# A change to a kernel

A Trainium2 kernel in Tile for eight cores. Each change is traced through the code before it is run; then its result is given, and at the end why.

## The inputs

From the reference program:

~~~python
kernel_name = 'mk_seq_postln_d1_jaxref_r4_0ffbc5'
_drawn_inputs = setup_float32
def setup_float32(seed: int=0):
    np.random.seed(seed)
    _w = jnp.asarray
    def _L0_attn_setup():
        import math
        import jax, jax.numpy as jnp
        import numpy as np
        NUM_HEAD = 16
        EMB = 512
        HEAD_DIM = EMB // NUM_HEAD
        B, T = (2, 512)
        def get_slopes(n):
            start = 2 ** (-2 ** (-(math.log2(n) - 3)))
            return np.array([start * start ** i for i in range(n)], dtype=np.float32)
        key = jax.random.key(0)
        ks = jax.random.split(key, 5)
        x = jax.random.normal(ks[0], (B, T, EMB), jnp.float32)
        def w(k, scale=0.02):
            return jax.random.normal(k, (EMB, EMB), jnp.float32) * scale
        return {'x': x, 'Wq': w(ks[1]), 'bq': jnp.zeros((EMB,), jnp.float32), 'Wk': w(ks[2]), 'bk': jnp.zeros((EMB,), jnp.float32), 'Wv': w(ks[3]), 'bv': jnp.zeros((EMB,), jnp.float32), 'Wo': w(ks[4], scale=0.02 / math.sqrt(24)), 'bo': jnp.zeros((EMB,), jnp.float32)}
    _L0_attn_in = _L0_attn_setup()
    def _L0_ffn_setup():
        import jax, jax.numpy as jnp
        import numpy as np
        D_MODEL = 512
        D_FF = 2048
        N_EXPERTS = 4
        B, S = (2, 512)
        key = jax.random.key(0)
        ks = jax.random.split(key, 6)
        scale = 0.02
        return {'hidden_states': jax.random.normal(ks[0], (B, S, D_MODEL), dtype=jnp.float32), 'Wr': jax.random.normal(ks[1], (D_MODEL, N_EXPERTS), dtype=jnp.float32) * scale, 'br': jnp.zeros((N_EXPERTS,), dtype=jnp.float32), 'Wg': jax.random.normal(ks[2], (N_EXPERTS, D_MODEL, D_FF), dtype=jnp.float32) * scale, 'Wu': jax.random.normal(ks[3], (N_EXPERTS, D_MODEL, D_FF), dtype=jnp.float32) * scale, 'Wd': jax.random.normal(ks[4], (N_EXPERTS, D_FF, D_MODEL), dtype=jnp.float32) * scale}
    _L0_ffn_in = _L0_ffn_setup()
    _d = {'L0_attn_x': _L0_attn_in['x'], 'L0_attn_Wq': _L0_attn_in['Wq'], 'L0_attn_bq': _L0_attn_in['bq'], 'L0_attn_Wk': _L0_attn_in['Wk'], 'L0_attn_bk': _L0_attn_in['bk'], 'L0_attn_Wv': _L0_attn_in['Wv'], 'L0_attn_bv': _L0_attn_in['bv'], 'L0_attn_Wo': _L0_attn_in['Wo'], 'L0_attn_bo': _L0_attn_in['bo'], 'L0_ffn_Wr': _L0_ffn_in['Wr'], 'L0_ffn_br': _L0_ffn_in['br'], 'L0_ffn_Wg': _L0_ffn_in['Wg'], 'L0_ffn_Wu': _L0_ffn_in['Wu'], 'L0_ffn_Wd': _L0_ffn_in['Wd']}
    _x0 = _d['L0_attn_x']
    _d['L0_attn_x'] = jax.random.normal(jax.random.fold_in(jax.random.key(0), 1), (4, 512, 512), dtype=_x0.dtype)
    del _x0
    return _d
def setup_float32(seed=0):
    import zlib
    import numpy as np
    out = dict(_drawn_inputs(seed))
    spreads = {'L0_attn_bq': (0.0, 0.8),
     'L0_attn_bk': (0.0, 0.8),
     'L0_attn_bv': (0.0, 0.8),
     'L0_attn_bo': (0.0, 0.1),
     'L0_ffn_br': (0.0, 0.394)}
    factors = {'L0_attn_Wq': 8.0, 'L0_attn_Wk': 8.0, 'L0_attn_Wv': 4.601, 'L0_attn_Wo': 3.733}
    for name, (base, spread) in spreads.items():
        noise = np.random.default_rng([zlib.crc32(name.encode()), seed]).standard_normal(out[name].shape)
        drawn = base * np.exp(spread * noise) if base else spread * noise
        out[name] = jnp.asarray(drawn.astype(out[name].dtype))
    for name, factor in factors.items():
        out[name] = (out[name] * factor).astype(out[name].dtype)
    return out
def setup_inputs():
    return {k: jnp.asarray(v).astype(jnp.bfloat16) for k, v in setup_float32(0).items()}
~~~

## The kernel

This version passes the check below.

~~~python
import math
import numpy as np
import ml_dtypes
import concourse.bass as bass
from concourse import mybir
from concourse.libnrt import (
    PhysicalAddress,
    get_dma_mask_from_physical,
    logical_to_physical_core_id,
)
from concourse.kernels.custom_comms.operand import DstId, remote_transfer
BF = mybir.dt.bfloat16
F32 = mybir.dt.float32
I32 = mybir.dt.int32
I16 = mybir.dt.int16
ALU = mybir.AluOpType
ACTF = mybir.ActivationFunctionType
AX = mybir.AxisListType
NEG = -1e30
SLOPES = np.array([2.0 ** (-0.5 * (h + 1)) for h in range(16)], dtype=np.float32)
def input_shard_spec():
    return {
        "L0_attn_x": (("core_a", "core_b"), None, None),
        "L0_ffn_Wg": (None, None, "hbm"),
        "L0_ffn_Wu": (None, None, "hbm"),
        "L0_ffn_Wd": (None, "hbm", None),
    }
def _tile_of(c, t):
    return c if t == 0 else 3 - c
def _consts():
    base = np.zeros((2, 128, 768), np.float32)
    kaug = np.zeros((2, 128, 512), np.float32)
    p = np.arange(128)
    cm = np.zeros((2, 128, 256), np.float32)
    for c in range(2):
        order = [c, 1 - c, 3 - c, 2 + c]
        kpos = np.concatenate([t * 128 + p for t in order])
        for t, off, nk in ((0, 0, 256), (1, 256, 512)):
            q = _tile_of(c, t) * 128 + p
            k = kpos[:nk]
            base[c, :, off : off + nk] = np.where(
                k[None, :] <= q[:, None], (k[None, :] - 511).astype(np.float32), NEG
            )
        m = 511 - kpos
        hi = (m // 16) * 16
        lo = m % 16
        ma = np.zeros(512)
        mb = np.zeros(512)
        if c == 0:
            ma[128:256] = NEG
        else:
            mb[384:512] = NEG
        for j in range(4):
            for r, v in enumerate((hi, lo, np.ones(512), ma, mb)):
                kaug[c, 32 * j + r] = v
    qaug = np.zeros((4, 2, 128), np.float32)
    for t in range(2):
        for j in range(4):
            qaug[:, t, 32 * j : 32 * j + 5] = (-1.0, -1.0, 0.0, 1.0 - t, 1.0 * t)
    tri = (p[:, None] < p[None, :]).astype(np.float32)
    cst = np.concatenate([tri, np.ones((128, 128)), NEG * (p[:, None] > p[None, :])], axis=1)
    qaug = np.tile(qaug.reshape(1, 1024), (128, 1))
    fc = np.zeros((128, 64), np.float32)
    fc[:, 0:8] = np.tile([4.0, 3.0, 2.0, 1.0], 2)
    fc[:, 16:24] = np.tile([1.0, -1.0, 1.0, -1.0], 2)
    fc[:, 32:40] = np.tile([0.0, 511.0, 512.0, 1023.0], 2)
    fc[:, 48] = -0.5
    for g in range(4):
        fc[:, 49 + g] = 1.0 / (math.sqrt(32.0) * SLOPES[4 * g + p // 32])
    iota = np.tile(np.arange(1024, dtype=np.int16)[None, :], (128, 1))
    b = ml_dtypes.bfloat16
    return base, kaug.astype(b), cst.astype(b), qaug.astype(b), fc, iota
def _phys(arm, r):
    return logical_to_physical_core_id(arm.logical - arm.logical % 8 + r, arm.node_id_4, trn_type="TRN2")
def _send(tcc, arm, jobs):
    transfers = []
    for r, mask, sem, src, dst in jobs:
        ph = _phys(arm, r)
        pa = PhysicalAddress.from_phys(ph)
        m = get_dma_mask_from_physical(arm.pa.phys, ph) & mask
        transfers.append(
            remote_transfer(
                dst_ids=[DstId(rid=pa.rid, pnc=pa.pnc)],
                dma_engine_mask=m,
                remote_sem=sem.sem,
                src=src,
                dst=dst,
            )
        )
    tcc.remote_dma_fused(transfers)
def kernel(tc, ins, outs):
    nc = tc.nc
    out = outs[0]
    x = ins["L0_attn_x"]
    Pool = mybir.EngineType.Pool
    ALL8 = [list(range(8))]
    d = {k.replace("L0_attn_", "").replace("L0_ffn_", ""): v for k, v in ins.items()}
    base_np, kaug_np, cst_np, qaug_np, fc_np, iota_np = _consts()
    base_d = nc.inline_tensor(base_np, name="c_base")
    kaug_d = nc.inline_tensor(kaug_np, name="c_kaug")
    ident_d = nc.inline_tensor(np.eye(128).astype(ml_dtypes.bfloat16), name="c_ident")
    cst_d = nc.inline_tensor(cst_np, name="c_cst")
    qaug_d = nc.inline_tensor(qaug_np, name="c_qaug")
    fc_d = nc.inline_tensor(fc_np, name="c_fc")
    iota_d = nc.inline_tensor(iota_np, name="c_iota")
    with tc.sbuf_pool(name="sb", bufs=1) as sb, tc.sbuf_pool(name="wk", bufs=2) as wk, tc.psum_pool(
        name="ps", bufs=1
    ) as ps, tc.manual_schedule(engines={mybir.EngineType.PE, mybir.EngineType.Activation, mybir.EngineType.DVE}):
        def S(shape, dt, name, tag=None):
            return sb.tile(shape, dt, name=name, tag=tag or name)
        rings = {}
        for tag, n in (("s", 2), ("t", 4), ("o", 2)):
            rings[tag] = [ps.tile([128, 512], F32, name=f"bank_{tag}{i}", tag=f"bank_{tag}{i}") for i in range(n)]
        def P(tag, dt=F32):
            bank = rings[tag].pop(0)
            rings[tag].append(bank)
            return bank if dt == F32 else bank[:].bitcast(BF)
        ident_t = S([128, 128], BF, "ident")
        nc.scalar.dma_start(out=ident_t[:], in_=ident_d[:, :])
        ident = ident_t[:]
        fcs = S([128, 64], F32, "fcs")
        nc.scalar.dma_start(out=fcs[:], in_=fc_d[:, :])
        wkk = S([128, 4, 512], BF, "wkk")
        nc.scalar.dma_start(out=wkk[:], in_=d["Wk"].rearrange("(k p) n -> p k n", p=128))
        c = nc.sync.partition_id() % 2
        xs = S([128, 4, 512], BF, "xs")
        for i, tl in enumerate((c, 1 - c, 3 - c, c + 2)):
            nc.sync.dma_start(out=xs[:, i, :], in_=x[0, bass.ds(tl * 128, 128), :])
        wq = S([128, 4, 512], BF, "wq")
        nc.sync.dma_start(out=wq[:], in_=d["Wq"].rearrange("(k p) n -> p k n", p=128))
        base = S([128, 768], F32, "base")
        nc.sync.dma_start(out=base[:], in_=base_d[bass.ds(c, 1), :, :].rearrange("o p n -> (o p) n"))
        bqk = S([128, 2, 4], BF, "bqk")
        nc.gpsimd.dma_start(out=bqk[:, 0, :], in_=d["bq"].rearrange("(g p) -> p g", p=128))
        nc.gpsimd.dma_start(out=bqk[:, 1, :], in_=d["bk"].rearrange("(g p) -> p g", p=128))
        brow = S([1, 1028], BF, "brow")
        nc.gpsimd.dma_start(out=brow[0:1, 0:512], in_=d["bv"].rearrange("(o n) -> o n", o=1))
        wv = S([128, 4, 512], BF, "wv")
        nc.sync.dma_start(out=wv[:], in_=d["Wv"].rearrange("(k p) n -> p k n", p=128))
        kaug = S([128, 512], BF, "kaug")
        nc.sync.dma_start(out=kaug[:], in_=kaug_d[bass.ds(c, 1), :, :].rearrange("o p n -> (o p) n"))
        cst = S([128, 384], BF, "cst")
        nc.sync.dma_start(out=cst[:], in_=cst_d[:, :])
        qaugm = [S([128, 2, 128], BF, f"qaugm{g}") for g in range(4)]
        for g in range(4):
            nc.gpsimd.dma_start(out=qaugm[g][:].rearrange("p t n -> p (t n)"), in_=qaug_d[:, 256 * g : 256 * g + 256])
        nc.gpsimd.dma_start(out=brow[0:1, 512:1024], in_=d["bo"].rearrange("(o n) -> o n", o=1))
        nc.gpsimd.dma_start(out=brow[0:1, 1024:1028], in_=d["br"].rearrange("(o n) -> o n", o=1))
        wr = S([128, 4, 4], BF, "wr")
        nc.gpsimd.dma_start(out=wr[:], in_=d["Wr"].rearrange("(k p) n -> p k n", p=128))
        wo = S([128, 4, 512], BF, "wo")
        nc.sync.dma_start(out=wo[:], in_=d["Wo"].rearrange("(k p) n -> p k n", p=128))
        iota = S([128, 1024], I16, "iota")
        nc.sync.dma_start(out=iota[:], in_=iota_d[:, :])
        wg, wu, wd = [], [], []
        for e in range(4):
            wgu = S([128, 2, 4, 1024], BF, f"wgu{e}")
            wg.append(wgu[:, 0])
            wu.append(wgu[:, 1])
            wd.append(S([128, 8, 512], BF, f"wd{e}"))
        for r in range(2):
            for hf in range(2):
                for e in (2 * r, 2 * r + 1):
                    for w, src in ((wg[e], d["Wg"]), (wu[e], d["Wu"])):
                        nc.sync.dma_start(
                            out=w[:, :, 512 * hf : 512 * hf + 512],
                            in_=src[e, :, 512 * hf : 512 * hf + 512].rearrange("(k p) n -> p k n", p=128),
                        )
            for e in (2 * r, 2 * r + 1):
                nc.sync.dma_start(out=wd[e][:], in_=d["Wd"][e].rearrange("(f p) n -> p f n", p=128))
        tri = cst[:, 0:128]
        ones = cst[:, 128:256]
        msk = cst[:, 256:384]
        one_row = cst[0:1, 128:256]
        bf32 = S([128, 2, 4], F32, "bf32")
        nc.gpsimd.tensor_tensor(out=bf32[:, 0, :], in0=bqk[:, 0, :], in1=fcs[:, 49:53], op=ALU.mult)
        nc.gpsimd.tensor_copy(out=bf32[:, 1, :], in_=bqk[:, 1, :])
        V = S([128, 4, 16, 33], BF, "V")
        nc.vector.memset(V[:, :, :, 32:33], 1.0)
        xT = S([128, 4, 512], BF, "xT")
        for k in range(4):
            pt = P("o", BF)
            for i in range(4):
                nc.tensor.transpose(pt[:, 128 * i : 128 * i + 128], xs[:, i, 128 * k : 128 * k + 128], ident)
            if k % 2 == 0:
                nc.scalar.copy(out=xT[:, k, :], in_=pt[:, 0:512])
            else:
                nc.vector.tensor_copy(out=xT[:, k, :], in_=pt[:, 0:512])
        QT = [S([128, 256], BF, f"QT{g}") for g in range(4)]
        KT = [S([128, 512], BF, f"KT{g}") for g in range(4)]
        xo = xT[:].rearrange("p k (a n) -> p k a n", n=128)
        def kproj(g):
            pk = P("t")
            for k in range(4):
                nc.tensor.matmul(
                    pk[:], lhsT=wkk[:, k, 128 * g : 128 * g + 128], rhs=xT[:, k, :], start=k == 0, stop=k == 3
                )
            nc.scalar.activation(
                out=KT[g][:], in_=pk[:], func=ACTF.Identity, bias=bf32[:, 1, g : g + 1], scale=1.0
            )
        def qproj(g):
            pq = P("t")
            for k in range(4):
                nc.tensor.matmul(
                    pq[:, 0:256].rearrange("p (a n) -> p a n", n=128),
                    lhsT=wq[:, k, 128 * g : 128 * g + 128],
                    rhs=xo[:, k, 0:4:2, :],
                    start=k == 0,
                    stop=k == 3,
                )
            nc.vector.tensor_scalar(
                out=QT[g][:], in0=pq[:, 0:256], scalar1=fcs[:, 49 + g : 50 + g], scalar2=bf32[:, 0, g : g + 1],
                op0=ALU.mult, op1=ALU.add,
            )
        def vproj(i):
            pv = P("o")
            for k in range(4):
                nc.tensor.matmul(
                    pv[:], lhsT=xT[:, k, 128 * i : 128 * i + 128], rhs=wv[:, k, :], start=k == 0, stop=False
                )
            nc.tensor.matmul(pv[:], lhsT=one_row, rhs=brow[0:1, 0:512], start=False, stop=True)
            nc.scalar.copy(out=V[:, i, :, 0:32], in_=pv[:].rearrange("p (h e) -> p h e", e=32))
        def smax(g, j, t):
            n, o = ((256, 0), (512, 256))[t]
            r = slice(32 * j, 32 * j + 32)
            pa = P("s")
            nc.tensor.matmul(
                pa[:, 0:n], lhsT=QT[g][r, 128 * t : 128 * t + 128], rhs=KT[g][r, 0:n], start=True, stop=True
            )
            junk = wk.tile([128, 512], BF, name="junk", tag="junk", bufs=1)
            nc.vector.tensor_tensor_reduce(
                out=junk[:, 0:n], in0=pa[:, 0:n], in1=base[:, o : o + n], scale=-1.0,
                scalar=3e38, op0=ALU.add, op1=ALU.min, accum_out=qaugm[g][:, t, 32 * j + 2 : 32 * j + 3],
            )
        qa = [None] * 4
        def augT(g):
            pt = P("o", BF)
            for t in range(2):
                nc.tensor.transpose(pt[:, 128 * t : 128 * t + 128], qaugm[g][:, t, :], ident)
            qa[g] = S([128, 256], BF, f"qa{g}")
            nc.scalar.copy(out=qa[g][:], in_=pt[:, 0:256])
        EX = {}
        def expo(g, u):
            banks = [P("t") for _ in range(4)]
            for b2 in range(2):
                bl = 2 * u + b2
                kb = slice(128 * bl, 128 * bl + 128)
                w = 256 if u == 0 else 128
                qs = slice(256 - w, 256)
                for src, lh in ((QT[g], KT[g]), (qa[g], kaug)):
                    for j in range(4):
                        r = slice(32 * j, 32 * j + 32)
                        nc.tensor.matmul(
                            banks[j][:, w * b2 : w * b2 + w], lhsT=lh[r, kb], rhs=src[r, qs],
                            start=(b2 == 0 and lh is not kaug), stop=False,
                        )
            for j in range(4):
                nc.tensor.matmul(banks[j][:, 0:128], lhsT=ident, rhs=msk, start=False, stop=True)
            for j in range(4):
                n = 512 if u == 0 else 256
                e = wk.tile([128, n], BF, name=f"e{u}", tag=f"e{u}", bufs=8)
                nc.scalar.activation(out=e[:], in_=banks[j][:, 0:n], func=ACTF.Exp, scale=float(SLOPES[4 * g + j]))
                EX[g, u, j] = e
        OT = S([128, 4, 2, 128], BF, "OT")
        def pv(g):
            po = P("o")
            pov = po[:, 0:264].rearrange("p (t j e) -> p t j e", t=2, e=33)
            for j in range(4):
                h = 4 * g + j
                e0, e1 = EX.pop((g, 0, j)), EX.pop((g, 1, j))
                for n, (lh, bl) in enumerate(((e0[:, 0:128], 0), (e0[:, 256:384], 1))):
                    nc.tensor.matmul(pov[:, 0, j, :], lhsT=lh, rhs=V[:, bl, h, :], start=n == 0, stop=n == 1)
                for n, (lh, bl) in enumerate(
                    ((e0[:, 128:256], 0), (e0[:, 384:512], 1), (e1[:, 0:128], 2), (e1[:, 128:256], 3))
                ):
                    nc.tensor.matmul(pov[:, 1, j, :], lhsT=lh, rhs=V[:, bl, h, :], start=n == 0, stop=n == 3)
            rec = wk.tile([128, 2, 4, 1], F32, name="rec", tag="rec")
            nc.vector.reciprocal(out=rec[:], in_=pov[:, :, :, 32:33])
            on = wk.tile([128, 2, 4, 32], BF, name="on", tag="on")
            nc.vector.tensor_tensor(
                out=on[:], in0=pov[:, :, :, 0:32], in1=rec[:].to_broadcast([128, 2, 4, 32]), op=ALU.mult
            )
            pt = P("o", BF)
            for t in range(2):
                nc.tensor.transpose(
                    pt[:, 128 * t : 128 * t + 128], on[:, t].rearrange("p j e -> p (j e)"), ident
                )
            nc.scalar.copy(out=OT[:, g].rearrange("p t n -> p (t n)"), in_=pt[:, 0:256])
        pw = {}
        def wo_part(gs, last=False):
            for t in range(2):
                if t not in pw:
                    pw[t] = P("s")
                    nc.tensor.matmul(pw[t][:], lhsT=one_row, rhs=brow[0:1, 512:1024], start=True, stop=False)
                    nc.tensor.matmul(pw[t][:], lhsT=ident, rhs=xs[:, 2 * t, :], start=False, stop=False)
                for g in gs:
                    nc.tensor.matmul(
                        pw[t][:], lhsT=OT[:, g, t, :], rhs=wo[:, g, :], start=False, stop=last and g == gs[-1]
                    )
        def inter(g, *others):
            units = [lambda j=j, t=t: smax(g, j, t) for j in range(4) for t in range(2)]
            n = len(others)
            for i, u in enumerate(units):
                u()
                for k in range(n * i // 8, n * (i + 1) // 8):
                    others[k]()
        L = lambda f, *a: (lambda: f(*a))
        kproj(0)
        qproj(0)
        inter(0, L(kproj, 1), L(qproj, 1), L(vproj, 0), L(vproj, 1), L(vproj, 2))
        inter(1, L(kproj, 2), L(qproj, 2), L(augT, 0), L(expo, 0, 0), L(vproj, 3), L(expo, 0, 1))
        inter(2, L(kproj, 3), L(qproj, 3), L(pv, 0), L(augT, 1), L(expo, 1, 0), L(expo, 1, 1))
        inter(3, L(pv, 1), L(augT, 2), L(expo, 2, 0), L(expo, 2, 1))
        augT(3)
        wo_part([0, 1])
        expo(3, 0)
        pv(2)
        expo(3, 1)
        wo_part([2])
        pv(3)
        wo_part([3], True)
        def lstats(r, nm):
            st = wk.tile([128, 6], F32, name="st", tag="st")
            mv = wk.tile([128, 2], F32, name="mv", tag="mv")
            rs = wk.tile([128, 2], F32, name="rs", tag="rs")
            nc.vector.bn_stats(out=st[:], in_=r)
            nc.vector.bn_aggr(out=mv[:], in_=st[:])
            nc.vector.tensor_scalar(out=rs[:, 1:2], in0=mv[:, 1:2], scalar1=1e-5, scalar2=None, op0=ALU.add)
            nc.gpsimd.tensor_tensor(out=rs[:, 0:1], in0=rs[:, 1:2], in1=fcs[:, 48:49], op=ALU.pow)
            return mv, rs
        def lapply(dst, r, mv, rs):
            nc.vector.tensor_scalar(
                out=dst, in0=r, scalar1=mv[:, 0:1], scalar2=rs[:, 0:1], op0=ALU.subtract, op1=ALU.mult
            )
        x1 = S([128, 2, 512], BF, "x1")
        stats = [lstats(pw[t][:], "a") for t in range(2)]
        for t in range(2):
            lapply(x1[:, t, :], pw[t][:], *stats[t])
        XO = S([128, 2, 512], BF, "XO")
        with tc.collective(replica_groups=ALL8, shared_outs=[XO[:]], sems=1, alternate_barrier_sems=True) as cc:
            for arm in tc.SwitchCoreId([Pool], n=512):
                rank = arm.logical % 8
                _send(cc, arm, [(rank ^ 1, 0xFFFF, cc.sems[0], x1[:], XO[:])])
            cc.wait_inc(cc.sems[0], 16, acquire=[XO[:]])
        lg = S([128, 4, 4], F32, "lg")
        mx = S([128, 4, 1], F32, "mx")
        sc = S([128, 4, 4], F32, "sc")
        sm = S([128, 4, 1], F32, "sm")
        oh = S([128, 4, 4], F32, "oh")
        ohs = S([128, 4, 4], BF, "ohs")
        pos = S([128, 4, 4], F32, "pos")
        ps_ = S([128, 4, 1], F32, "ps_")
        ex = S([128, 2, 4], F32, "ex")
        tw = S([128, 2, 1], F32, "tw")
        cnt = S([1, 4], I32, "cnt")
        cntf = S([1, 4], F32, "cntf")
        Pm = [S([128, 4, 512], BF, f"Pm{r}") for r in range(2)]
        f24 = lambda o: fcs[:, o : o + 8].rearrange("p (i e) -> p i e", e=4)
        def route(hh, X):
            w = slice(2 * hh, 2 * hh + 2)
            XT = S([128, 8, 128], BF, f"XT{hh}", "wq" if hh == 0 else None)
            pt = P("t", BF)
            for k in range(4):
                for i in range(2):
                    q = 2 * k + i
                    nc.tensor.transpose(pt[:, 128 * q : 128 * q + 128], X[:, i, 128 * k : 128 * k + 128], ident)
            XTf = XT[:].rearrange("p q n -> p (q n)")
            nc.scalar.copy(out=XTf[:, 0:512], in_=pt[:, 0:512])
            nc.vector.tensor_copy(out=XTf[:, 512:1024], in_=pt[:, 512:1024])
            pl = P("o")
            for i in range(2):
                nc.tensor.matmul(
                    pl[:, 4 * i : 4 * i + 4], lhsT=one_row, rhs=brow[0:1, 1024:1028], start=True, stop=False
                )
                for k in range(4):
                    nc.tensor.matmul(
                        pl[:, 4 * i : 4 * i + 4], lhsT=XT[:, 2 * k + i, :], rhs=wr[:, k, :],
                        start=False, stop=k == 3,
                    )
            plv = pl[:, 0:8].rearrange("p (i e) -> p i e", e=4)
            nc.vector.tensor_copy(out=lg[:, w], in_=plv)
            nc.vector.tensor_reduce(out=mx[:, w], in_=lg[:, w], axis=AX.X, op=ALU.max)
            nc.vector.tensor_tensor(
                out=sc[:, w], in0=lg[:, w], in1=mx[:, w].to_broadcast([128, 2, 4]), op=ALU.is_equal
            )
            nc.vector.tensor_tensor(out=sc[:, w], in0=sc[:, w], in1=f24(0), op=ALU.mult)
            nc.vector.tensor_reduce(out=sm[:, w], in_=sc[:, w], axis=AX.X, op=ALU.max)
            nc.vector.tensor_tensor(
                out=oh[:, w], in0=sc[:, w], in1=sm[:, w].to_broadcast([128, 2, 4]), op=ALU.is_equal
            )
            nc.vector.tensor_tensor(out=ohs[:, w], in0=oh[:, w], in1=f24(16), op=ALU.mult)
            pr = P("o")
            if hh == 1:
                for i in range(4):
                    nc.tensor.matmul(pr[:, 8:12], lhsT=ones, rhs=ohs[:, i, :], start=i == 0, stop=i == 3)
                nc.vector.tensor_tensor(out=cntf[:], in0=pr[0:1, 8:12], in1=fcs[0:1, 16:20], op=ALU.mult)
                nc.vector.tensor_scalar(out=cnt[:], in0=cntf[:], scalar1=1.0, scalar2=None, op0=ALU.max)
                pr = P("o")
            prv = pr[:, 0:8].rearrange("p (i e) -> p i e", e=4)
            nc.tensor.matmul(prv, lhsT=tri, rhs=ohs[:, w], start=True, stop=False)
            if hh == 1:
                for i in range(2):
                    nc.tensor.matmul(
                        prv, lhsT=ones, rhs=ohs[:, i : i + 1, :].to_broadcast([128, 2, 4]), start=False, stop=False
                    )
            nc.tensor.matmul(prv[:, 1, :], lhsT=ones, rhs=ohs[:, 2 * hh, :], start=False, stop=True)
            nc.vector.tensor_tensor(out=pos[:, w], in0=prv, in1=f24(32), op=ALU.add)
            nc.vector.tensor_tensor(out=pos[:, w], in0=pos[:, w], in1=oh[:, w], op=ALU.mult)
            nc.vector.tensor_reduce(out=ps_[:, w], in_=pos[:, w], axis=AX.X, op=ALU.add)
            for r in range(2):
                for i in (2 * hh, 2 * hh + 1):
                    nc.vector.tensor_scalar(
                        out=Pm[r][:, i, :], in0=iota[:, 512 * r : 512 * r + 512], scalar1=ps_[:, i], scalar2=None,
                        op0=ALU.is_equal,
                    )
        route(0, x1)
        nc.vector.tensor_tensor(
            out=ex[:], in0=lg[:, 0:2], in1=mx[:, 0:2].to_broadcast([128, 2, 4]), op=ALU.subtract
        )
        nc.scalar.activation(out=ex[:], in_=ex[:], func=ACTF.Exp)
        nc.vector.tensor_reduce(out=tw[:], in_=ex[:], axis=AX.X, op=ALU.add)
        nc.vector.reciprocal(out=tw[:], in_=tw[:])
        dum = S([128, 1], F32, "dum")
        nc.scalar.activation(out=dum[:], in_=fcs[:, 48:49], func=ACTF.Silu)
        route(1, XO)
        XPs = [x1[:, 0, :], x1[:, 1, :], XO[:, 0, :], XO[:, 1, :]]
        srs = {}
        def load_counts(e):
            n = nc.tensor.value_load(cnt[0:1, e : e + 1], min_val=1, max_val=512)
            sr = nc.tensor.shape_register(e)
            nc.tensor.move_shape([sr], [[(1 if e % 2 == 0 else -1, n)]])
            srs[e] = sr
        def view(ap, e):
            v = ap[:, 0:512] if e % 2 == 0 else ap[:, 511::-1]
            return v.shape_from_register(srs[e])
        PT = [S([128, 512], BF, f"PT{b}") for b in range(8)]
        Xs = [[S([128, 512], BF, f"Xs{r}{k}", f"KT{k}" if r == 0 else None) for k in range(4)] for r in range(2)]
        Y = [[None] * 4, [None] * 4]
        YS = [None, None]
        H = [[None] * 8, [None] * 8]
        def permute(r):
            for k in range(4):
                px = P("s")
                for e in (2 * r, 2 * r + 1):
                    for i in range(4):
                        nc.tensor.matmul(
                            view(px, e),
                            lhsT=XPs[i][:, 128 * k : 128 * k + 128],
                            rhs=view(Pm[r][:, i, :], e),
                            start=i == 0,
                            stop=i == 3,
                        )
                if k % 2 == 0:
                    nc.scalar.copy(out=Xs[r][k][:], in_=px[:])
                else:
                    nc.vector.tensor_copy(out=Xs[r][k][:], in_=px[:])
        def ptrans(r):
            for b in range(4):
                pt = P("o", BF)
                for i in range(4):
                    nc.tensor.transpose(
                        pt[:, 128 * i : 128 * i + 128], Pm[r][:, i, 128 * b : 128 * b + 128], ident
                    )
                nc.scalar.copy(out=PT[4 * r + b][:], in_=pt[:, 0:512])
        def gu(r):
            for f in range(8):
                pg = P("s")
                pu = P("t")
                for e in (2 * r, 2 * r + 1):
                    for pp, w in ((pg, wg[e]), (pu, wu[e])):
                        for k in range(4):
                            nc.tensor.matmul(
                                view(pp, e), lhsT=w[:, k, 128 * f : 128 * f + 128], rhs=view(Xs[r][k], e),
                                start=k == 0, stop=k == 3,
                            )
                sg = wk.tile([128, 512], BF, name="sg", tag="sg")
                nc.scalar.activation(out=sg[:], in_=pg[:], func=ACTF.Silu)
                H[r][f] = wk.tile([128, 512], BF, name="H", tag="e1", bufs=8)
                nc.vector.tensor_tensor(out=H[r][f][:], in0=pu[:], in1=sg[:], op=ALU.mult)
        def down(r):
            for q in range(4):
                py = P("o")
                for e in (2 * r, 2 * r + 1):
                    for f in range(8):
                        nc.tensor.matmul(
                            view(py, e), lhsT=wd[e][:, f, 128 * q : 128 * q + 128], rhs=view(H[r][f], e),
                            start=f == 0, stop=f == 7,
                        )
                Y[r][q] = S([128, 512], BF, f"Y{r}{q}", f"Y{q}")
                if q % 2 == 0:
                    nc.scalar.copy(out=Y[r][q][:], in_=py[:])
                else:
                    nc.vector.tensor_copy(out=Y[r][q][:], in_=py[:])
        def ytrans(r):
            YS[r] = S([128, 4, 512], BF, f"YS{r}", f"Pm{r}")
            for b in range(4):
                pt = P("s", BF)
                for q in range(4):
                    nc.tensor.transpose(
                        pt[:, 128 * q : 128 * q + 128], Y[r][q][:, 128 * b : 128 * b + 128], ident
                    )
                if b % 2 == 0:
                    nc.scalar.copy(out=YS[r][:, b, :], in_=pt[:, 0:512])
                else:
                    nc.vector.tensor_copy(out=YS[r][:, b, :], in_=pt[:, 0:512])
        load_counts(0)
        load_counts(1)
        permute(0)
        load_counts(2)
        load_counts(3)
        ptrans(0)
        gu(0)
        permute(1)
        ptrans(1)
        down(0)
        Z = S([128, 2, 4, 2, 512], BF, "Z", "wgu0")
        nc.gpsimd.memset(Z[:].rearrange("p a b i n -> p (a b i n)").bitcast(F32), 0.0)
        gu(1)
        ytrans(0)
        down(1)
        up = {}
        for i in (2, 0, 3, 1):
            up[i] = P("t")
            for b in range(4):
                nc.tensor.matmul(
                    up[i][:], lhsT=PT[b][:, 128 * i : 128 * i + 128], rhs=YS[0][:, b, :], start=b == 0, stop=False
                )
        ytrans(1)
        ysend = S([128, 2, 512], BF, "ysend", "wkk")
        R = S([128, 2, 512], BF, "R", "wv")
        u0 = S([128, 2, 512], F32, "u0")
        fin = S([128, 2, 512], BF, "fin")
        def unperm(i):
            for b in range(4):
                nc.tensor.matmul(
                    up[i][:], lhsT=PT[4 + b][:, 128 * i : 128 * i + 128], rhs=YS[1][:, b, :],
                    start=False, stop=b == 3,
                )
            if i >= 2:
                nc.scalar.copy(out=ysend[:, i - 2, :], in_=up[i][:])
            else:
                nc.vector.scalar_tensor_tensor(
                    out=u0[:, i, :], in0=up[i][:], scalar=tw[:, i], in1=x1[:, i, :], op0=ALU.mult, op1=ALU.add
                )
        with tc.collective(replica_groups=ALL8, shared_outs=[R[:]], sems=2, alternate_barrier_sems=True) as cc:
            for t in range(2):
                unperm(2 + t)
                for arm in tc.SwitchCoreId([Pool], n=512):
                    rank = arm.logical % 8
                    _send(cc, arm, [(rank ^ 1, 0xFFFF, cc.sems[t], ysend[:, t], R[:, t])])
                unperm(t)
            for t in range(2):
                cc.wait_inc(cc.sems[t], 16, acquire=[R[:, t]])
        with tc.collective(replica_groups=ALL8, shared_outs=[Z[:]], sems=4, alternate_barrier_sems=True) as cc:
            for t in range(2):
                r = wk.tile([128, 512], F32, name="r", tag="r")
                nc.vector.scalar_tensor_tensor(
                    out=r[:], in0=R[:, t, :], scalar=tw[:, t], in1=u0[:, t, :], op0=ALU.mult, op1=ALU.add
                )
                mv, rs = lstats(r[:], "b")
                lapply(fin[:, t, :], r[:], mv, rs)
                for arm in tc.SwitchCoreId([Pool], n=512):
                    rank = arm.logical % 8
                    b, c_ = rank // 2, rank % 2
                    dst = Z[:, t, b, c_ if t == 0 else 1 - c_, :]
                    _send(cc, arm, [(0, 0xFFFF, cc.sems[2 * t + b // 2], fin[:, t], dst)])
            for t in range(2):
                for arm in tc.SwitchCoreId([Pool], n=512):
                    if arm.logical % 8 == 0:
                        for bb in range(2):
                            cc.wait_inc(
                                cc.sems[2 * t + bb], 64 if bb == 0 else 32, acquire=[Z[:, t, 2 * bb : 2 * bb + 2]]
                            )
        for t in range(2):
            for b in range(4):
                (nc.sync if b % 2 == 0 else nc.scalar).dma_start(
                    out=out[b, 256 * t : 256 * t + 256, :].rearrange("(i p) n -> p i n", p=128),
                    in_=Z[:, t, b],
                )
~~~

## The check

Each version is built for the chip and then run in the instruction-level simulator with its race detector on. The run must end, and the outputs must be finite and agree with the reference within bounds. A version can fail by a data race, a semaphore race, a deadlock, NaN or inf, wrong values, a read of memory that it has not written, or a refusal by the build. The simulator fills memory that was never written with NaN and refuses most reads of bytes that still belong to an earlier tile. Tile gives a tile its slot at its first write; tiles of one tag take their slots in the order in which the code first writes them, while other ready work may be reordered; a deadlock over slots is found when the kernel is built. The race detector takes semaphore waits and drains, with what follows from them, as order. Queue order serves between TensorE's matmuls and transposes, except in the row-tile case below; on another engine it does not order a compute instruction's write after an earlier compute instruction's read, whatever the distance. It also counts as data races, when nothing orders them, two engines on one PSUM bank and 32-partition quadrant, reads included; two matmuls from different row tiles of one tiling mode into one bank and quadrant; and two Pool instructions in which different Q7 cores both read or both write the same 16 partitions, the cores being counted from each operand's start partition. A wait on an engine's compute instruction covers its earlier compute instructions. Most reads of SBUF or PSUM bytes last written under another tensor's name are refused, padding included.

## Change 1, to the kernel above

~~~diff
--- before.py
+++ after.py
@@ -58,12 +58,18 @@
         for j in range(4):
             qaug[:, t, 32 * j : 32 * j + 5] = (-1.0, -1.0, 0.0, 1.0 - t, 1.0 * t)
     tri = (p[:, None] < p[None, :]).astype(np.float32)
-    cst = np.concatenate([tri, np.ones((128, 128)), NEG * (p[:, None] > p[None, :])], axis=1)
+    e0 = np.zeros((128, 128))
+    e0[0] = 1.0
+    e01 = np.zeros((128, 128))
+    e01[0:2] = 1.0
+    offr = np.zeros((128, 8))
+    offr[0] = np.tile([0.0, 512.0, 512.0, 1024.0], 2)
+    offr[1] = np.tile([0.0, -1.0, 0.0, -1.0], 2)
+    cst = np.concatenate([tri, np.ones((128, 128)), NEG * (p[:, None] > p[None, :]), e0, e01, offr], axis=1)
     qaug = np.tile(qaug.reshape(1, 1024), (128, 1))
     fc = np.zeros((128, 64), np.float32)
     fc[:, 0:8] = np.tile([4.0, 3.0, 2.0, 1.0], 2)
     fc[:, 16:24] = np.tile([1.0, -1.0, 1.0, -1.0], 2)
-    fc[:, 32:40] = np.tile([0.0, 511.0, 512.0, 1023.0], 2)
     fc[:, 48] = -0.5
     for g in range(4):
         fc[:, 49 + g] = 1.0 / (math.sqrt(32.0) * SLOPES[4 * g + p // 32])
@@ -133,19 +139,30 @@
         bqk = S([128, 2, 4], BF, "bqk")
         nc.gpsimd.dma_start(out=bqk[:, 0, :], in_=d["bq"].rearrange("(g p) -> p g", p=128))
         nc.gpsimd.dma_start(out=bqk[:, 1, :], in_=d["bk"].rearrange("(g p) -> p g", p=128))
-        brow = S([1, 1028], BF, "brow")
+        zt = S([128, 512], BF, "zt")
+        nc.vector.memset(zt[:], 0.0)
+        brow = S([128, 1032], BF, "brow")
+        nc.vector.memset(brow[:], 0.0)
+        def warm(n):
+            for _ in range(n):
+                bank = P("s")
+                nc.tensor.matmul(bank[:], lhsT=zt[:, 0:128], rhs=zt[:], start=True, stop=True)
+        warm(10)
         nc.gpsimd.dma_start(out=brow[0:1, 0:512], in_=d["bv"].rearrange("(o n) -> o n", o=1))
         wv = S([128, 4, 512], BF, "wv")
         nc.sync.dma_start(out=wv[:], in_=d["Wv"].rearrange("(k p) n -> p k n", p=128))
         kaug = S([128, 512], BF, "kaug")
         nc.sync.dma_start(out=kaug[:], in_=kaug_d[bass.ds(c, 1), :, :].rearrange("o p n -> (o p) n"))
-        cst = S([128, 384], BF, "cst")
+        cst = S([128, 648], BF, "cst")
         nc.sync.dma_start(out=cst[:], in_=cst_d[:, :])
         qaugm = [S([128, 2, 128], BF, f"qaugm{g}") for g in range(4)]
         for g in range(4):
             nc.gpsimd.dma_start(out=qaugm[g][:].rearrange("p t n -> p (t n)"), in_=qaug_d[:, 256 * g : 256 * g + 256])
         nc.gpsimd.dma_start(out=brow[0:1, 512:1024], in_=d["bo"].rearrange("(o n) -> o n", o=1))
-        nc.gpsimd.dma_start(out=brow[0:1, 1024:1028], in_=d["br"].rearrange("(o n) -> o n", o=1))
+        for i in range(2):
+            nc.gpsimd.dma_start(
+                out=brow[0:1, 1024 + 4 * i : 1028 + 4 * i], in_=d["br"].rearrange("(o n) -> o n", o=1)
+            )
         wr = S([128, 4, 4], BF, "wr")
         nc.gpsimd.dma_start(out=wr[:], in_=d["Wr"].rearrange("(k p) n -> p k n", p=128))
         wo = S([128, 4, 512], BF, "wo")
@@ -171,7 +188,12 @@
         tri = cst[:, 0:128]
         ones = cst[:, 128:256]
         msk = cst[:, 256:384]
-        one_row = cst[0:1, 128:256]
+        e0 = cst[:, 384:512]
+        e01 = cst[:, 512:640]
+        offr = cst[:, 640:648]
+        QTz = [None] + [S([128, 4, 256], BF, f"QTz{g}") for g in range(1, 4)]
+        for g in range(1, 4):
+            nc.vector.memset(QTz[g][:].rearrange("p j n -> p (j n)"), 0.0)
         bf32 = S([128, 2, 4], F32, "bf32")
         nc.gpsimd.tensor_tensor(out=bf32[:, 0, :], in0=bqk[:, 0, :], in1=fcs[:, 49:53], op=ALU.mult)
         nc.gpsimd.tensor_copy(out=bf32[:, 1, :], in_=bqk[:, 1, :])
@@ -212,21 +234,27 @@
                 out=QT[g][:], in0=pq[:, 0:256], scalar1=fcs[:, 49 + g : 50 + g], scalar2=bf32[:, 0, g : g + 1],
                 op0=ALU.mult, op1=ALU.add,
             )
+            if g:
+                for j in range(4):
+                    r = slice(32 * j, 32 * j + 32)
+                    nc.gpsimd.tensor_copy(out=QTz[g][r, j, :], in_=QT[g][r, :])
         def vproj(i):
             pv = P("o")
             for k in range(4):
                 nc.tensor.matmul(
                     pv[:], lhsT=xT[:, k, 128 * i : 128 * i + 128], rhs=wv[:, k, :], start=k == 0, stop=False
                 )
-            nc.tensor.matmul(pv[:], lhsT=one_row, rhs=brow[0:1, 0:512], start=False, stop=True)
+            nc.tensor.matmul(pv[:], lhsT=e0, rhs=brow[:, 0:512], start=False, stop=True)
             nc.scalar.copy(out=V[:, i, :, 0:32], in_=pv[:].rearrange("p (h e) -> p h e", e=32))
         def smax(g, j, t):
             n, o = ((256, 0), (512, 256))[t]
             r = slice(32 * j, 32 * j + 32)
             pa = P("s")
-            nc.tensor.matmul(
-                pa[:, 0:n], lhsT=QT[g][r, 128 * t : 128 * t + 128], rhs=KT[g][r, 0:n], start=True, stop=True
-            )
+            q = slice(128 * t, 128 * t + 128)
+            if g:
+                nc.tensor.matmul(pa[:, 0:n], lhsT=QTz[g][:, j, q], rhs=KT[g][:, 0:n], start=True, stop=True)
+            else:
+                nc.tensor.matmul(pa[:, 0:n], lhsT=QT[g][r, q], rhs=KT[g][r, 0:n], start=True, stop=True)
             junk = wk.tile([128, 512], BF, name="junk", tag="junk", bufs=1)
             nc.vector.tensor_tensor_reduce(
                 out=junk[:, 0:n], in0=pa[:, 0:n], in1=base[:, o : o + n], scale=-1.0,
@@ -291,7 +319,7 @@
             for t in range(2):
                 if t not in pw:
                     pw[t] = P("s")
-                    nc.tensor.matmul(pw[t][:], lhsT=one_row, rhs=brow[0:1, 512:1024], start=True, stop=False)
+                    nc.tensor.matmul(pw[t][:], lhsT=e0, rhs=brow[:, 512:1024], start=True, stop=False)
                     nc.tensor.matmul(pw[t][:], lhsT=ident, rhs=xs[:, 2 * t, :], start=False, stop=False)
                 for g in gs:
                     nc.tensor.matmul(
@@ -334,102 +362,123 @@
             )
         x1 = S([128, 2, 512], BF, "x1")
         stats = [lstats(pw[t][:], "a") for t in range(2)]
-        for t in range(2):
-            lapply(x1[:, t, :], pw[t][:], *stats[t])
+        lapply(x1[:, 0, :], pw[0][:], *stats[0])
+        nb = S([128, 1], F32, "nb")
+        nc.vector.scalar_tensor_tensor(
+            out=nb[:], in0=stats[1][0][:, 0:1], scalar=-1.0, in1=stats[1][1][:, 0:1], op0=ALU.mult, op1=ALU.mult
+        )
+        nc.scalar.activation(
+            out=x1[:, 1, :], in_=pw[1][:], func=ACTF.Identity, bias=nb[:], scale=stats[1][1][:, 0:1]
+        )
+        warm(6)
         XO = S([128, 2, 512], BF, "XO")
         with tc.collective(replica_groups=ALL8, shared_outs=[XO[:]], sems=1, alternate_barrier_sems=True) as cc:
             for arm in tc.SwitchCoreId([Pool], n=512):
                 rank = arm.logical % 8
                 _send(cc, arm, [(rank ^ 1, 0xFFFF, cc.sems[0], x1[:], XO[:])])
             cc.wait_inc(cc.sems[0], 16, acquire=[XO[:]])
-        lg = S([128, 4, 4], F32, "lg")
         mx = S([128, 4, 1], F32, "mx")
+        nmx = S([128, 2, 1], F32, "nmx")
         sc = S([128, 4, 4], F32, "sc")
         sm = S([128, 4, 1], F32, "sm")
         oh = S([128, 4, 4], F32, "oh")
         ohs = S([128, 4, 4], BF, "ohs")
-        pos = S([128, 4, 4], F32, "pos")
+        pj = S([128, 4, 4], F32, "pj")
         ps_ = S([128, 4, 1], F32, "ps_")
         ex = S([128, 2, 4], F32, "ex")
         tw = S([128, 2, 1], F32, "tw")
         cnt = S([1, 4], I32, "cnt")
-        cntf = S([1, 4], F32, "cntf")
         Pm = [S([128, 4, 512], BF, f"Pm{r}") for r in range(2)]
-        f24 = lambda o: fcs[:, o : o + 8].rearrange("p (i e) -> p i e", e=4)
         def route(hh, X):
             w = slice(2 * hh, 2 * hh + 2)
+            ii = (2 * hh, 2 * hh + 1)
             XT = S([128, 8, 128], BF, f"XT{hh}", "wq" if hh == 0 else None)
-            pt = P("t", BF)
+            for half in range(2):
+                pt = P("t", BF)
+                for q in range(4):
+                    k, i = 2 * half + q // 2, q % 2
+                    nc.tensor.transpose(pt[:, 128 * q : 128 * q + 128], X[:, i, 128 * k : 128 * k + 128], ident)
+                dst = XT[:, 4 * half : 4 * half + 4, :].rearrange("p q n -> p (q n)")
+                if half == 0:
+                    nc.scalar.copy(out=dst, in_=pt[:, 0:512])
+                else:
+                    nc.vector.tensor_copy(out=dst, in_=pt[:, 0:512])
+            pl = P("o")
+            nc.tensor.matmul(pl[:, 0:8], lhsT=e0, rhs=brow[:, 1024:1032], start=True, stop=False)
             for k in range(4):
                 for i in range(2):
-                    q = 2 * k + i
-                    nc.tensor.transpose(pt[:, 128 * q : 128 * q + 128], X[:, i, 128 * k : 128 * k + 128], ident)
-            XTf = XT[:].rearrange("p q n -> p (q n)")
-            nc.scalar.copy(out=XTf[:, 0:512], in_=pt[:, 0:512])
-            nc.vector.tensor_copy(out=XTf[:, 512:1024], in_=pt[:, 512:1024])
-            pl = P("o")
-            for i in range(2):
-                nc.tensor.matmul(
-                    pl[:, 4 * i : 4 * i + 4], lhsT=one_row, rhs=brow[0:1, 1024:1028], start=True, stop=False
-                )
-                for k in range(4):
                     nc.tensor.matmul(
                         pl[:, 4 * i : 4 * i + 4], lhsT=XT[:, 2 * k + i, :], rhs=wr[:, k, :],
-                        start=False, stop=k == 3,
+                        start=False, stop=(k == 3 and i == 1),
                     )
             plv = pl[:, 0:8].rearrange("p (i e) -> p i e", e=4)
-            nc.vector.tensor_copy(out=lg[:, w], in_=plv)
-            nc.vector.tensor_reduce(out=mx[:, w], in_=lg[:, w], axis=AX.X, op=ALU.max)
-            nc.vector.tensor_tensor(
-                out=sc[:, w], in0=lg[:, w], in1=mx[:, w].to_broadcast([128, 2, 4]), op=ALU.is_equal
-            )
-            nc.vector.tensor_tensor(out=sc[:, w], in0=sc[:, w], in1=f24(0), op=ALU.mult)
+            nc.vector.tensor_reduce(out=mx[:, w], in_=plv, axis=AX.X, op=ALU.max)
+            for n, i in enumerate(ii):
+                nc.vector.scalar_tensor_tensor(
+                    out=sc[:, i, :], in0=plv[:, n, :], scalar=mx[:, i], in1=fcs[:, 0:4], op0=ALU.is_equal, op1=ALU.mult
+                )
             nc.vector.tensor_reduce(out=sm[:, w], in_=sc[:, w], axis=AX.X, op=ALU.max)
+            for i in ii:
+                nc.vector.scalar_tensor_tensor(
+                    out=ohs[:, i, :], in0=sc[:, i, :], scalar=sm[:, i], in1=fcs[:, 16:20], op0=ALU.is_equal, op1=ALU.mult
+                )
             nc.vector.tensor_tensor(
                 out=oh[:, w], in0=sc[:, w], in1=sm[:, w].to_broadcast([128, 2, 4]), op=ALU.is_equal
             )
-            nc.vector.tensor_tensor(out=ohs[:, w], in0=oh[:, w], in1=f24(16), op=ALU.mult)
+            if hh == 0:
+                nc.vector.tensor_scalar(out=nmx[:], in0=mx[:, 0:2], scalar1=-1.0, scalar2=None, op0=ALU.mult)
+                for i in range(2):
+                    nc.scalar.activation(
+                        out=ex[:, i, :], in_=plv[:, i, :], func=ACTF.Exp, bias=nmx[:, i], accum_out=tw[:, i]
+                    )
+            else:
+                pc = P("o")
+                for i in range(4):
+                    nc.tensor.matmul(pc[:, 0:4], lhsT=ones, rhs=ohs[:, i, :], start=i == 0, stop=i == 3)
+                nc.vector.tensor_scalar(out=cnt[:], in0=pc[0:1, 0:4], scalar1=1.0, scalar2=None, op0=ALU.abs_max)
             pr = P("o")
-            if hh == 1:
-                for i in range(4):
-                    nc.tensor.matmul(pr[:, 8:12], lhsT=ones, rhs=ohs[:, i, :], start=i == 0, stop=i == 3)
-                nc.vector.tensor_tensor(out=cntf[:], in0=pr[0:1, 8:12], in1=fcs[0:1, 16:20], op=ALU.mult)
-                nc.vector.tensor_scalar(out=cnt[:], in0=cntf[:], scalar1=1.0, scalar2=None, op0=ALU.max)
-                pr = P("o")
             prv = pr[:, 0:8].rearrange("p (i e) -> p i e", e=4)
-            nc.tensor.matmul(prv, lhsT=tri, rhs=ohs[:, w], start=True, stop=False)
+            nc.tensor.matmul(pr[:, 0:8], lhsT=e01, rhs=offr, start=True, stop=False)
+            nc.tensor.matmul(prv, lhsT=tri, rhs=ohs[:, w], start=False, stop=False)
             if hh == 1:
                 for i in range(2):
                     nc.tensor.matmul(
                         prv, lhsT=ones, rhs=ohs[:, i : i + 1, :].to_broadcast([128, 2, 4]), start=False, stop=False
                     )
             nc.tensor.matmul(prv[:, 1, :], lhsT=ones, rhs=ohs[:, 2 * hh, :], start=False, stop=True)
-            nc.vector.tensor_tensor(out=pos[:, w], in0=prv, in1=f24(32), op=ALU.add)
-            nc.vector.tensor_tensor(out=pos[:, w], in0=pos[:, w], in1=oh[:, w], op=ALU.mult)
-            nc.vector.tensor_reduce(out=ps_[:, w], in_=pos[:, w], axis=AX.X, op=ALU.add)
+            for n, i in enumerate(ii):
+                nc.vector.tensor_tensor_reduce(
+                    out=pj[:, i, :], in0=prv[:, n, :], in1=oh[:, i, :], scale=1.0, scalar=0.0,
+                    op0=ALU.mult, op1=ALU.add, accum_out=ps_[:, i],
+                )
             for r in range(2):
-                for i in (2 * hh, 2 * hh + 1):
+                for i in ii:
                     nc.vector.tensor_scalar(
                         out=Pm[r][:, i, :], in0=iota[:, 512 * r : 512 * r + 512], scalar1=ps_[:, i], scalar2=None,
                         op0=ALU.is_equal,
                     )
         route(0, x1)
-        nc.vector.tensor_tensor(
-            out=ex[:], in0=lg[:, 0:2], in1=mx[:, 0:2].to_broadcast([128, 2, 4]), op=ALU.subtract
-        )
-        nc.scalar.activation(out=ex[:], in_=ex[:], func=ACTF.Exp)
-        nc.vector.tensor_reduce(out=tw[:], in_=ex[:], axis=AX.X, op=ALU.add)
-        nc.vector.reciprocal(out=tw[:], in_=tw[:])
+        warm(6)
+        route(1, XO)
         dum = S([128, 1], F32, "dum")
         nc.scalar.activation(out=dum[:], in_=fcs[:, 48:49], func=ACTF.Silu)
-        route(1, XO)
+        nc.vector.reciprocal(out=tw[:], in_=tw[:])
+        warm(4)
         XPs = [x1[:, 0, :], x1[:, 1, :], XO[:, 0, :], XO[:, 1, :]]
         srs = {}
-        def load_counts(e):
-            n = nc.tensor.value_load(cnt[0:1, e : e + 1], min_val=1, max_val=512)
-            sr = nc.tensor.shape_register(e)
-            nc.tensor.move_shape([sr], [[(1 if e % 2 == 0 else -1, n)]])
-            srs[e] = sr
+        def load_counts(*es):
+            ns = [
+                nc.values_load(
+                    cnt[0:1, e : e + 1], engines=(mybir.EngineType.PE,), min_val=1, max_val=512,
+                    skip_runtime_bounds_check_because="a count of at most 512 tokens, clamped to at least 1",
+                )
+                for e in es
+            ]
+            for e in es:
+                srs[e] = nc.tensor.shape_register(e)
+            nc.tensor.move_shape(
+                [srs[e] for e in es], [[(1 if e % 2 == 0 else -1, n)] for e, n in zip(es, ns)]
+            )
         def view(ap, e):
             v = ap[:, 0:512] if e % 2 == 0 else ap[:, 511::-1]
             return v.shape_from_register(srs[e])
@@ -503,11 +552,9 @@
                     nc.scalar.copy(out=YS[r][:, b, :], in_=pt[:, 0:512])
                 else:
                     nc.vector.tensor_copy(out=YS[r][:, b, :], in_=pt[:, 0:512])
-        load_counts(0)
-        load_counts(1)
+        load_counts(0, 1)
         permute(0)
-        load_counts(2)
-        load_counts(3)
+        load_counts(2, 3)
         ptrans(0)
         gu(0)
         permute(1)
~~~

### Trace

1. Hunks in order.
- `_consts`: adds `e0`, `e01`, `offr` to `cst` (384 to 648 columns) and drops `fc[:, 32:40]`.
- Setup: new `zt`; `brow` becomes [128, 1032] with a memset; `warm` uses the "s" banks; `br` is loaded twice.
- `cst` tile is widened; new views `e0`, `e01`, `offr`; new `QTz1..3`, [128, 4, 256] BF, zeroed on VectorE.
- `qproj`: Pool copies into `QTz`. `vproj` and `wo_part`: the bias comes through `e0`. `smax`: full-height lhsT for g > 0.
- Norm: `x1[:, 1]` on ScalarE, with new `nb`; `warm(6)`.
- `route`: two "t" banks, one bias matmul, fused vector operations, `accum_out=tw`, count by `abs_max`, offsets by matmul; `lg`, `pos`, `cntf` go and `nmx`, `pj` come.
- `load_counts` takes several experts.

2. Constants. Is the bias still the same sum? `e0[0] = 1.0`, the other rows are 0, so output row m is `brow[0, n]` plus 127 products of zero. Rows 1..127 of `brow` come from `nc.vector.memset(brow[:], 0.0)`, under that name, so no NaN enters. The DMAs to row 0 overlap the memset and Tile orders them.
Offsets: rows 0 and 1 sum to 0, 511, 512, 1023, the removed constants. 512, 1024 and -1 are exact in bf16. No remaining line reads `fcs[:, 32:40]`.

3. Names. Does `pv` disturb the new `e0`? It binds `e0, e1 = EX.pop(...)` locally and never needs the constant. `vproj` and `wo_part` read the outer one. `one_row` has no reader left.

4. Warm banks. Calls are 10, 6, 6 and 4, all even against two "s" banks, so the rotation is unmoved. The second call comes after both readers of `pw[0]` and `pw[1]`; those are VectorE and ScalarE reads of tracked tiles, so TensorE waits on them. `zt` is written before use.

5. `QTz`. For g = 1, j = 0 the copy writes partitions 0..31 of slice 0; j = 1 writes 32..63 of slice 1; j = 3 writes 96..127 of slice 3. All else is zero from the memset, so the 128-row contraction with `KT[g]` equals the old 32-row one.
Do Q7 cores collide? Counted from the start, cores 0 and 1 serve each slice, the same for each g at a given j. The full-height Pool operations on `bf32` precede them through VectorE's read of `bf32` in `qproj`. The later `pow` follows TensorE's read of `QTz[3]` through scores, softmax and `pw`. Ordered on both sides.

6. Norm. `nb` = -mean·rstd, so rstd·x + nb is the same value. The two instructions that write `x1` read different banks, ScalarE's follows VectorE's `bn_stats` of `pw[1]` through `nb`, and `stats` holds two buffers of each two-slot tag.

7. `route`. `pl` opens with one `start=True` over columns 0:8, then eight accumulating matmuls; the second group no longer clears the first's bits. ScalarE reads `plv`, as VectorE did. Can they meet in one bank? The activation needs `nmx`, which VectorE computes after its last `plv` read, and the wait covers the earlier ones. `tw` becomes the sum of exp(l - max), inverted after `route(1, XO)` and before `unperm`.
Counts: `pc` holds n or -n, and `abs_max` with 1.0 gives max(n, 1). `pr` starts over columns 0:8 and then accumulates; the product with `oh` summed gives the former position.

8. `load_counts(0, 1)` makes two loads and one `move_shape` with lists of equal length. The former call already passed lists. The builder's limits on it are not printed.

9. Space. Do the added tiles fit? Bytes per partition before the change, pool `sb`:
- `ident` 256, `fcs` 256, `wkk` 4096, `xs` 4096, `wq` 4096: 12800.
- `base` 3072, `brow` 2056, `wv` 4096, `kaug` 1024, `cst` 768: 23816.
- `qaugm` 2048, `wo` 4096, `iota` 2048: 32008.
- `wgu` 4 × 16384 = 65536: 97544. `wd` 4 × 8192 = 32768: 130312.
- `V` 4224, `xT` 4096, `QT` 2048, `KT` 4096, `qa` 2048, `OT` 2048: 148872.
- `x1` 2048, `XO` 2048, `Pm` 8192, `XT1` 2048: 163208.
- `PT` 8192, `Xs1` 4096, `Y` 4096, `u0` 4096, `fin` 2048: 185736.
`XT0`, `Xs0`, `YS`, `Z`, `ysend` and `R` share tags with older tiles.
Pool `wk`: `junk` 1024, tag e0 8 × 1024, tag e1 8 × 1024 (`H` sets the size), `on` 1024, `sg` 2048, `r` 4096: 24576.
Together 210312. Small tiles (`bqk`, `wr`, `bf32`, routing tiles, `rec`, `st`, `mv`, `rs`, `dum`) take somewhat under 1 KiB padded to 32 bytes, so about 211200.

10. The Trainium skill's SBUF page gives 224 KiB active on trn2 and about 208 KiB after the descriptor scratch, 212992 bytes. The version before the change lies about 1.8 KB below.
Additions: `zt` 1024; `QTz1..3` each 4 × 256 × 2 = 2048, so 6144; `cst` 648 - 384 = 264 columns, 528; `brow` 8. That is 7704. The removed `lg` and `cntf` give back about 100 bytes against new `nmx` and `nb`; `pj` replaces `pos` evenly.
New total: about 218900, near 5900 bytes over.

11. Does a tag give that back? `S` uses `tag=tag or name`, so `zt` and every `QTz` have their own slot in the one-buffer pool, open to the end. `QTz` is not laid over `PT`, `Pm` or `Y`, although those are first written later. The excess is larger than all the small tiles together, so a misjudged pad does not reverse it. Only a smaller descriptor scratch than 16 KiB would, and no printed line sets one.

12. Weighing. Arithmetic, bank order and Pool order all close. The sum does not: `QTz` and `zt` put about 214 KiB into about 208 KiB. This would be met at allocation, before any simulation, on every schedule. The doubt is the exact limit of the builder. The forecast is a refusal for lack of space.

Verdict before the run: the build refuses it (chance of passing: 34 in 100).

### Result

The version was refused by the build.

~~~text
ValueError: Not enough space for pool "wk" with 24.25 kb per partition, max_allocated=0 in MemoryType.SB. There was 18.3125 kb per partition left
Pool allocated at kernel.py:126
~~~

## Trying a fix

Steps 9 to 11 found it: pool "wk" asks 24.25 kb, 18.3125 kb is left, so 6080 bytes are missing. Three `QTz` tiles hold 6144 and `zt` 1024. They need slots of later tiles: `Pm0`, `Pm1`, `u0` and `PT0` are first written after their last reads.

~~~diff
--- before.py
+++ after.py
@@ -140,5 +140,5 @@
         nc.gpsimd.dma_start(out=bqk[:, 0, :], in_=d["bq"].rearrange("(g p) -> p g", p=128))
         nc.gpsimd.dma_start(out=bqk[:, 1, :], in_=d["bk"].rearrange("(g p) -> p g", p=128))
-        zt = S([128, 512], BF, "zt")
+        zt = S([128, 512], BF, "zt", "PT0")
         nc.vector.memset(zt[:], 0.0)
         brow = S([128, 1032], BF, "brow")
@@ -192,5 +192,7 @@
         e01 = cst[:, 512:640]
         offr = cst[:, 640:648]
-        QTz = [None] + [S([128, 4, 256], BF, f"QTz{g}") for g in range(1, 4)]
+        QTz = [None] + [
+            S([128, 4, 256], BF, f"QTz{g}", tag) for g, tag in ((1, "Pm0"), (2, "Pm1"), (3, "u0"))
+        ]
         for g in range(1, 4):
             nc.vector.memset(QTz[g][:].rearrange("p j n -> p (j n)"), 0.0)
~~~

Sharing returns 7168 bytes against 6080 missing, leaving 1088. `QTz` is last read in `smax`, before `route` writes `Pm`; `zt` is last read in `warm(4)`, before `ptrans(0)` writes `PT0`. `Pm`, `u0` and `PT0` are written in full before they are read, and no cycle of slot waits arises. The remaining risk is a fault that the allocation hid, such as the builder's handling of the new `values_load` and `move_shape` calls. Chance of passing: 82 in 100.

The patched version stopped with an error in the simulator.

~~~text
concourse.bass_interp.WorkerFailure: Worker process crashed during simulation: 7 (exit code 1), 8 (exit code 1)
Worker 7 raised NotImplementedError: DVE TensorScalarPtr wait:S[PE_88]>=447 out=[dt.int32@cnt_1342_set:[[4, 1], [1, 4]]] in=[dt.float32@bank_o1_112_set:[[512, 1], [1, 4]], 1] op0=AluOpType.abs_max reverse0=False op1=AluOpType.bypass reverse1=False apply_transpose=False is_tensor_scalar_addr=False is_scalar_tensor_tensor=False is_tensor_tensor_scan=False negate_second_output=False  update:S[DVE_88]++1 layer=timed_kernel: abs_max has no VectorE implementation on trn2 (neuron-cc rejects it); use GpSimd
(The other workers' errors are in this exception's `raised`, and on stderr.)
~~~

### A second try, on top of the first

The space fault is gone: the build now passes, and the simulator reaches `route(1, XO)`, where an operation that the refusal had hidden shows. The message names a VectorE instruction that reads `bank_o1` and writes `cnt` with `op0=AluOpType.abs_max`, which has no VectorE implementation on trn2. That is the new `tensor_scalar` on `pc[0:1, 0:4]`; no other printed line uses `abs_max`. `pc` holds n for even experts and -n for odd ones, because `ohs` carries the signs of `fcs[:, 16:20]`. The repair has to supply max(n, 1) from supported operations. GpSimd, which the message suggests, cannot read PSUM. Multiplying by the same signs gives n exactly, and `max` with 1.0 then clamps it. This restores `cntf` and its two instructions for this line only, while the separate bank `pc` and the other fused operations stay.

~~~diff
--- before.py
+++ after.py
@@ -391,4 +391,5 @@
         tw = S([128, 2, 1], F32, "tw")
         cnt = S([1, 4], I32, "cnt")
+        cntf = S([1, 4], F32, "cntf")
         Pm = [S([128, 4, 512], BF, f"Pm{r}") for r in range(2)]
         def route(hh, X):
@@ -438,5 +439,6 @@
                 for i in range(4):
                     nc.tensor.matmul(pc[:, 0:4], lhsT=ones, rhs=ohs[:, i, :], start=i == 0, stop=i == 3)
-                nc.vector.tensor_scalar(out=cnt[:], in0=pc[0:1, 0:4], scalar1=1.0, scalar2=None, op0=ALU.abs_max)
+                nc.vector.tensor_tensor(out=cntf[:], in0=pc[0:1, 0:4], in1=fcs[0:1, 16:20], op=ALU.mult)
+                nc.vector.tensor_scalar(out=cnt[:], in0=cntf[:], scalar1=1.0, scalar2=None, op0=ALU.max)
             pr = P("o")
             prv = pr[:, 0:8].rearrange("p (i e) -> p i e", e=4)
~~~

Both instructions ran in the version before the change, with the same operand kinds, so VectorE has them. A product with -1 and a zero count is -0.0, which `max` raises to 1. `cntf` costs 32 padded bytes of about 1088 free. `pc` has one reader engine as before. What remains is a fault later than `route(1, XO)`: the shape registers filled in pairs, or the shared slots. Both close when traced. Chance of passing: 86 in 100.

The patched version passed the check.

The patch cures both faults for the check: the space fits, and the count uses operations that VectorE has; it was not run on a chip. It gives up the single-instruction write of `cnt`. By the sum, the three `QTz` overlays alone suffice, with 64 bytes spare before `cntf` and 32 after, but no run tested them without `zt` on `PT0`. `fin`, also 2048 bytes and first written late, could host `QTz3` instead of `u0`.

## Why change 1 failed

The rule that decides the case is that the slots of all open SBUF pools must fit together; the Trainium skill's SBUF page puts the usable space near 208 KiB per partition. The kernel before the change was protected by about 1600 spare bytes. With `cst`, `zt`, `QTz` and the small tiles in padded bytes, the change adds 7680.

The second rule came from the simulator: VectorE on trn2 implements no `abs_max`. The former count stayed clear of it with `mult` by the signs and then `max`.

On a chip. The build refuses this version, so no program exists and nothing reaches a chip.

The trace in hindsight. The forecast was right. Steps 9 to 11 decided it: `wk` without its small tiles is 24576 bytes, and `rec`, `st`, `mv` and `rs` in two buffers of 32 bytes add 256, which gives the message's 24.25 kb. Step 10 is slightly off: it adds 528 bytes for `cst` and 8 for `brow`, where padding makes them 544 and 0. This does not change the forecast. Step 5 gives too short a reason for the Pool order: VectorE's read in `qproj` covers only the `tensor_tensor` that writes `bf32[:, 0, :]`. The `tensor_copy` into `bf32[:, 1, :]` is read by ScalarE in `kproj`, and it precedes the copies into `QTz` through `KT[0]`, the scores of group 0 and VectorE's reads of them before it writes `QT[1]`. The order that step 5 claims still holds.

Step 7 is right in its arithmetic, that `abs_max` with 1.0 gives max(n, 1), but it did not ask whether VectorE has the operation, so step 12's "Arithmetic, bank order and Pool order all close" left out a second fault. The refusal for space hid it until the first try. The list form of `move_shape` in step 8 passed in the patched version.

To carry over. When a change adds or widens SBUF tiles in a kernel already near the limit, add all pools in padded bytes per partition and check whether any new tile shares a tag with one whose life does not meet its own. Check too that the engine implements each operation that the change introduces, since a refusal for space hides it.
